# A change to a kernel

A Trainium2 kernel in raw Bass. Each change is traced through the code before it is run; then its result is given, and at the end why.

## The inputs

The reference program's inputs, by name, type and shape:

~~~text
x: float32 [12500, 48]
src: int32 [200000]
dst: int32 [200000]
edge_attr_32: float32 [200000, 32]
edge_attr_48: float32 [200000, 48]
L0_gnn_W1: float32 [128, 128]
L0_gnn_b1: float32 [128]
L0_gnn_W2: float32 [128, 48]
L0_gnn_b2: float32 [48]
L1_gnn_eps: float32 [1]
~~~

## The kernel

This version passes the check below.

~~~python
from contextlib import ExitStack
import concourse.bass as bass
from concourse import mybir
F32 = mybir.dt.float32
I32 = mybir.dt.int32
U32 = mybir.dt.uint32
ALU = mybir.AluOpType
ACT = mybir.ActivationFunctionType
AX = mybir.AxisListType
N = 12500
D = 48
DE = 32
H = 128
E = 200000
P = 128
TILES = 4
GE = P * TILES
UNROLL = 4
WIN = 48
GROUPS = -(-E // (GE * UNROLL)) * UNROLL
ITERS = GROUPS // UNROLL
EPAD = GROUPS * GE
HALVES = GROUPS // 2
GP = GROUPS // 4
BLK = 100
NP = N // BLK
CHUNKS = 10
CB = BLK // CHUNKS
NBANKS = 4
ACCW = P * ITERS
XROWS = N + 1
TROWS = -(-(XROWS + P) // P) * P
NORM_EPS = 1e-5
assert NP * BLK == N and ACCW >= N and GP <= P and CB * D <= GE and WIN + D + DE == P
assert 4 * GE + GROUPS * TILES + TROWS // P * D <= ACCW
def build(nc, x, xT, src_tiles, dst_tiles, dst_groups, e32, e48, w1, w2, b1, b2, eps, ident, iota, center,
          earlier, spare, out):
    ctx = ExitStack()
    with ctx:
        def sb(name, shape, dt=F32):
            return ctx.enter_context(nc.sbuf_tensor(name, shape, dt))
        def pb(name, shape, dt=F32):
            return ctx.enter_context(nc.psum_tensor(name, shape, dt))
        def sem(name):
            return ctx.enter_context(nc.semaphore(name))
        def sems(name, n):
            return [sem(f"{name}{k}") for k in range(n)]
        x1_dram = nc.dram_tensor("x1_dram", (N, D), F32, kind="Internal").ap()
        table = [nc.dram_tensor(f"table{n}_dram", (TROWS, D), F32, kind="Internal").ap() for n in range(2)]
        ident_sb = sb("ident_sb", [P, P])
        iota_sb = sb("iota_sb", [P, WIN])
        center_sb = sb("center_sb", [D, D])
        w1_dst = sb("w1_dst", [D, H])
        w2_sb = sb("w2_sb", [H, D])
        b1_sb = sb("b1_sb", [H, 1])
        b2_sb = sb("b2_sb", [P, D])
        res_scale = sb("res_scale", [P, 1])
        norm_eps = sb("norm_eps", [P, 1])
        zeros = sb("zeros", [D, P])
        ones = sb("ones", [GP, P])
        low = sb("low", [GP, 4])
        high = sb("high", [GP, 4])
        base = sb("base", [GP, 4])
        wide = sb("wide", [GP, 4])
        spread = sb("spread", [GP, GP, 4])
        base_row = sb("base_row", [1, GROUPS], I32)
        n_wide = sb("n_wide", [1, 1])
        n_wide_i = sb("n_wide_i", [1, 1], I32)
        rel = sb("rel", [P, GROUPS + 1, TILES])
        idx = sb("idx", [P, UNROLL, TILES], U32)
        edge = sb("edge", [P, UNROLL, TILES, P])
        e48_sb = sb("e48_sb", [P, UNROLL, TILES, D])
        x_win = sb("x_win", [D, UNROLL, WIN])
        w_edge = sb("w_edge", [P, UNROLL, H])
        edgeT = sb("edgeT", [P, 2, GE])
        hT = sb("hT", [H, 2, GE])
        pre1 = sb("pre1", [P, 2, TILES, D])
        msg = sb("msg", [P, 2, TILES, D])
        acc = [sb("acc0", [D, ACCW]), sb("acc1", [P, ACCW])]
        dst_g = acc[1][0:GP, 0:4 * GE].bitcast(I32)
        dst_t = acc[1][:, 4 * GE:4 * GE + GROUPS * TILES].bitcast(I32)
        zero_table = acc[1][:, 4 * GE + GROUPS * TILES:4 * GE + GROUPS * TILES + TROWS // P * D]
        feats = sb("feats", [NP, BLK, D])
        resid = sb("resid", [NP, BLK, D])
        square = sb("square", [NP, 2, CB, D])
        mean = sb("mean", [NP, BLK])
        var = sb("var", [NP, BLK])
        std = sb("std", [NP, BLK])
        rstd = sb("rstd", [NP, BLK])
        dst_idx = sb("dst_idx", [P, TILES], U32)
        dst_f = sb("dst_f", [P, TILES])
        w_full = sb("w_full", [P, H])
        earlier_sb = sb("earlier_sb", [P, P])
        spare_sb = sb("spare_sb", [P, 1])
        same = sb("same", [P, P])
        same_earlier = sb("same_earlier", [P, P])
        n_earlier = sb("n_earlier", [P, 1])
        to_spare = sb("to_spare", [P, 1])
        target = sb("target", [P, 1], U32)
        addend = sb("addend", [P, D])
        ps_t = [pb(f"ps_t{k}", [P, GE]) for k in range(2)]
        ps_h = [pb(f"ps_h{k}", [H, GE]) for k in range(2)]
        ps_a = pb("ps_a", [WIN, H])
        ps_m = pb("ps_m", [P, TILES, D])
        ps_s = pb("ps_s", [D, WIN])
        ps_nodes = [*ps_t, *ps_h]
        ps_row, ps_merged = ps_t[1][:, 0:P], ps_h[1][:, 0:D]
        s_dst_g = sem("s_dst_g")
        s_dst_t = sem("s_dst_t")
        s_ident = sem("s_ident")
        s_const = sem("s_const")
        s_set = sem("s_set")
        s_spread = sem("s_spread")
        s_wide = sem("s_wide")
        s_windows = sem("s_windows")
        s_n_wide = sem("s_n_wide")
        s_known = sem("s_known")
        s_prologue = sem("s_prologue")
        s_narrow = sem("s_narrow")
        s_general = sem("s_general")
        s_passed = sem("s_passed")
        s_xT = sem("s_xT")
        s_x = sem("s_x")
        s_x1 = sem("s_x1")
        s_out = sem("s_out")
        N_CONST = 14
        def layer_sems(n):
            per_slot = {"idx": 2, "edges": 2, "window": UNROLL, "rows": UNROLL}
            counts = ("onehot", "awin", "stat", "trans", "edgeT", "pre", "h", "msgp", "sum", "msg", "seg", "acc",
                      "nodes", "resid", "square", "var", "std", "norm")
            return {**{w: sems(f"s{n}_{w}", k) for w, k in per_slot.items()}, **{w: sem(f"s{n}_{w}") for w in counts}}
        def general_sems(n):
            counts = ("zeroed", "table", "idx", "edges", "dst", "rows", "trans", "edgeT", "pre", "h", "msgp", "sum",
                      "msg", "row", "same", "merged", "addend", "added", "step")
            return {w: sem(f"g{n}_{w}") for w in counts}
        S0, S1 = layer_sems(0), layer_sems(1)
        G0, G1 = general_sems(0), general_sems(1)
        block = ctx.enter_context(nc.Block())
        def wait_group(eng, s, i, u, back=0):
            if isinstance(i, int) and UNROLL * i + u - back < 0:
                return
            eng.wait_ge(s, i * UNROLL + (u - back + 1))
        def wait_count(eng, s, h, per, n):
            if isinstance(h, int) and per * h + n <= 0:
                return
            eng.wait_ge(s, h * per + n)
        def peeled(eng, body, count=ITERS):
            body(0)
            with eng.Fori(1, count) as i:
                body(i)
        def first_group(i, u):
            return isinstance(i, int) and i == 0 and u == 0
        def by_width(eng, general, windowed):
            eng.wait_ge(s_known, 2)
            wide_groups = eng.value_load(n_wide_i[0:1, 0:1], min_val=0, max_val=GROUPS)
            with eng.If(wide_groups > 0):
                general()
            with eng.Else():
                windowed()
        def store_nodes(sp, S, dram, done):
            nodes = dram.rearrange("(p k) f -> p k f", p=NP)
            for c in range(CHUNKS):
                sp.wait_ge(S["norm"], c + 1)
                sp.dma_start(nodes[:, c * CB:(c + 1) * CB, :], feats[:, c * CB:(c + 1) * CB, :]).then_inc(done, 16)
        @block.sync
        def _(sp):
            def load_idx(done, i, h, slot):
                sp.dma_start(idx[:, slot:slot + 2, :].rearrange("p g t -> p (g t)"),
                             src_tiles[:, bass.ds(i * (UNROLL * TILES) + h * 2 * TILES, 2 * TILES)]).then_inc(done, 16)
            def load_e32(done, half, slot):
                sp.dma_start(edge[:, slot:slot + 2, :, 2 * D:P].rearrange("p g t f -> p (g t) f"),
                             e32[bass.ds(half, 1), :, :].rearrange("a p (t f) -> (a p) t f", f=DE)).then_inc(done, 16)
            def load_e48(done, half, slot):
                sp.dma_start(e48_sb[:, slot:slot + 2, :, :].rearrange("p g t f -> p (g t f)"),
                             e48[bass.ds(half, 1), :, :].rearrange("a p n -> (a p) n")).then_inc(done, 16)
            load_idx(S0["idx"][0], 0, 0, 0)
            sp.dma_start(dst_g, dst_groups).then_inc(s_dst_g, 16)
            load_idx(S0["idx"][1], 0, 1, 2)
            sp.dma_start(dst_t, dst_tiles).then_inc(s_dst_t, 16)
            def loads0(i):
                for u in range(UNROLL):
                    if u % 2 == 0:
                        wait_group(sp, S0["trans"], i, u + 1, back=UNROLL)
                        if not isinstance(i, int):
                            load_idx(S0["idx"][u // 2], i, u // 2, u)
                        load_e32(S0["edges"][u // 2], i * 2 + u // 2, u)
                    wait_group(sp, S0["awin"], i, u, back=UNROLL)
                    first = sp.value_load(base_row[0:1, bass.ds(i * UNROLL + u, 1)], min_val=0, max_val=N - WIN)
                    sp.dma_start(x_win[:, u, :], xT[:, bass.ds(first, WIN)]).then_inc(S0["window"][u], 16)
            def loads1(i):
                for h in range(2):
                    wait_group(sp, S1["sum"], i, 2 * h + 1, back=UNROLL)
                    load_idx(S1["idx"][h], i, h, 2 * h)
                    load_e48(S1["edges"][h], i * 2 + h, 2 * h)
            def windowed():
                peeled(sp, loads0)
                sp.wait_ge(S0["trans"], GROUPS)
                loads1(0)
                store_nodes(sp, S0, x1_dram, s_x1)
                with sp.Fori(1, ITERS) as i:
                    loads1(i)
                store_nodes(sp, S1, out, s_out)
                sp.wait_ge(s_x1, 16 * CHUNKS)
                sp.wait_ge(s_out, 16 * CHUNKS)
            def general_layer(G, n):
                def loads(h):
                    wait_count(sp, G["added"], h, 32 * TILES, 0)
                    sp.dma_start(idx[:, 0:2, :].rearrange("p g t -> p (g t)"),
                                 src_tiles[:, bass.ds(h * 2 * TILES, 2 * TILES)]).then_inc(G["idx"], 16)
                    (load_e48 if n else load_e32)(G["edges"], h, 0)
                sp.wait_ge(G["zeroed"], 1)
                sp.dma_start(table[n].rearrange("(p r) f -> p (r f)", p=P), zero_table).then_inc(G["table"], 16)
                peeled(sp, loads, HALVES)
                sp.wait_ge(G["added"], 16 * TILES * GROUPS)
                sp.wait_ge(G["table"], 16)
                sp.dma_start(resid[:, :, :].rearrange("p k f -> p (k f)"),
                             table[n][0:N, :].rearrange("(p k) f -> p (k f)", p=NP)).then_inc(G["table"], 16)
            def general():
                for u in range(UNROLL):
                    sp.wait_ge(S0["rows"][u], 16 * TILES)
                sp.dma_start(feats[:, :, :].rearrange("p k f -> p (k f)"),
                             x[0:N, :].rearrange("(p k) f -> p (k f)", p=NP)).then_inc(s_x, 16)
                general_layer(G0, 0)
                store_nodes(sp, S0, x1_dram, s_x1)
                sp.wait_ge(s_x1, 16 * CHUNKS)
                general_layer(G1, 1)
                store_nodes(sp, S1, out, s_out)
                sp.wait_ge(s_out, 16 * CHUNKS)
            by_width(sp, general, windowed)
        @block.gpsimd
        def _(pool):
            def gather(cols, rows_of, index, done):
                pool.indirect_dma_start(out=cols, out_offset=None, in_=rows_of,
                                        in_offset=bass.IndirectOffsetOnAxis(ap=index, axis=0)).then_inc(done, 16)
            def gathers(S, rows_of, read, i):
                for u in range(UNROLL):
                    pool.wait_ge(S["idx"][u // 2], i * 16 + 16)
                    wait_group(pool, S[read], i, u, back=UNROLL)
                    pool.sem_inc(s_passed, 1)
                    for t in range(TILES):
                        gather(edge[:, u, t, D:2 * D], rows_of, idx[:, u, t:t + 1], S["rows"][u])
            gathers(S0, x, "trans", 0)
            def windowed():
                with pool.Fori(1, ITERS) as i:
                    gathers(S0, x, "trans", i)
                pool.wait_ge(s_x1, 16 * CHUNKS)
                peeled(pool, lambda i: gathers(S1, x1_dram, "sum", i))
            def general_layer(G, n):
                def steps(h):
                    for u in range(2):
                        pool.wait_ge(G["idx"], h * 16 + 16)
                        wait_count(pool, G["dst"], h, 2, u + 1)
                        pool.sem_inc(s_passed, 1)
                        for t in range(TILES):
                            gather(edge[:, u, t, D:2 * D], x1_dram if n else x, idx[:, u, t:t + 1], G["rows"])
                            if n == 0:
                                gather(edge[:, u, t, 0:D], x, dst_idx[:, t:t + 1], G["rows"])
                        for t in range(TILES):
                            wait_count(pool, G["addend"], h, 2 * TILES, u * TILES + t + 1)
                            pool.sem_inc(s_passed, 1)
                            pool.indirect_dma_start(out=table[n], in_=addend[:, :], in_offset=None, compute_op=ALU.add,
                                                    out_offset=bass.IndirectOffsetOnAxis(ap=target[:, :], axis=0),
                                                    ).then_inc(G["added"], 16)
                pool.wait_ge(G["table"], 16)
                peeled(pool, steps, HALVES)
            def general():
                for u in range(UNROLL):
                    pool.wait_ge(S0["rows"][u], 16 * TILES)
                general_layer(G0, 0)
                pool.wait_ge(s_x1, 16 * CHUNKS)
                general_layer(G1, 1)
            by_width(pool, general, windowed)
        @block.scalar
        def _(act):
            act.dma_start(ident_sb[:, :], ident).then_inc(s_ident, 16)
            for dst, src in ((iota_sb, iota), (w1_dst, w1[0:D, :]), (w2_sb, w2), (b1_sb, b1),
                             (b2_sb, b2.to_broadcast([P, D])), (res_scale, eps.to_broadcast([P, 1])),
                             (center_sb, center), (w_full, w1), (earlier_sb, earlier), (spare_sb, spare)):
                act.dma_start(dst[:, :], src).then_inc(s_const, 16)
            for u in range(UNROLL):
                act.dma_start(w_edge[D:P, u, :], w1[D:P, :]).then_inc(s_const, 16)
            act.dma_start(acc[0][:, 0:N], xT).then_inc(s_xT, 16)
            act.wait_ge(s_const, 16 * N_CONST)
            def steps0(i):
                for u in range(UNROLL):
                    wait_group(act, S0["pre"], i, u, back=2)
                    wait_group(act, S0["trans"], i, u)
                    nc.scalar.activation(edgeT[:, u % 2, :], ps_t[u % 2][:, :], ACT.Copy).then_inc(S0["edgeT"], 1)
                    wait_group(act, S0["msgp"], i, u, back=2)
                    wait_group(act, S0["pre"], i, u)
                    nc.scalar.activation(hT[:, u % 2, :], ps_h[u % 2][:, :], ACT.Relu, bias=b1_sb[:, :]).then_inc(S0["h"], 1)
            def steps1(i):
                for u in range(UNROLL):
                    wait_group(act, S1["seg"], i, u, back=2)
                    wait_group(act, S1["sum"], i, u)
                    nc.scalar.activation(msg[:, u % 2, :, :], pre1[:, u % 2, :, :], ACT.Relu).then_inc(S1["msg"], 1)
            def norm(S, in_psum):
                for c in range(CHUNKS + 1):
                    if c < CHUNKS:
                        if c >= 2:
                            act.wait_ge(S["var"], c - 1)
                        if in_psum:
                            act.wait_ge(S["nodes"], c + 1)
                            centred = ps_nodes[c % NBANKS][0:NP, 0:CB * D].rearrange("p (k f) -> p k f", f=D)
                        else:
                            act.wait_ge(S["resid"], c + 1)
                            centred = resid[:, c * CB:(c + 1) * CB, :]
                        nc.scalar.activation(square[:, c % 2, :, :], centred, ACT.Square).then_inc(S["square"], 1)
                    if c >= 1:
                        b = c - 1
                        act.wait_ge(S["var"], b + 1)
                        nc.scalar.activation(std[:, b * CB:(b + 1) * CB], var[:, b * CB:(b + 1) * CB], ACT.Sqrt,
                                             bias=norm_eps[0:NP, :], scale=1.0 / D).then_inc(S["std"], 1)
            def windowed():
                peeled(act, steps0)
                norm(S0, in_psum=True)
                peeled(act, steps1)
                norm(S1, in_psum=False)
            def general_steps0(h):
                for u in range(2):
                    wait_count(act, G0["trans"], h, 2, u + 1)
                    nc.scalar.activation(edgeT[:, 0, :], ps_t[0][:, :], ACT.Copy).then_inc(G0["edgeT"], 1)
                    wait_count(act, G0["pre"], h, 2, u + 1)
                    nc.scalar.activation(hT[:, 0, :], ps_h[0][:, :], ACT.Relu, bias=b1_sb[:, :]).then_inc(G0["h"], 1)
            def general_steps1(h):
                for u in range(2):
                    wait_count(act, G1["sum"], h, 2, u + 1)
                    nc.scalar.activation(msg[:, 0, :, :], pre1[:, 0, :, :], ACT.Relu).then_inc(G1["msg"], 1)
            def general():
                peeled(act, general_steps0, HALVES)
                norm(S0, in_psum=False)
                peeled(act, general_steps1, HALVES)
                norm(S1, in_psum=False)
            act.wait_ge(s_set, 1)
            by_width(act, general, windowed)
        @block.tensor
        def _(pe):
            pe.wait_ge(s_set, 1)
            pe.wait_ge(s_spread, 1)
            nc.tensor.matmul(ps_t[0][:, 0:GROUPS], lhsT=ones[:, :], rhs=spread[:, :, :].rearrange("p q c -> p (q c)"),
                             start=True, stop=True).then_inc(s_windows, 1)
            pe.wait_ge(s_wide, 1)
            nc.tensor.matmul(ps_t[1][:, 0:4], lhsT=ones[:, :], rhs=wide[:, :], start=True, stop=True).then_inc(s_n_wide, 1)
            pe.wait_ge(s_ident, 16)
            pe.wait_ge(s_const, 16 * N_CONST)
            def sum_messages(S, i, u, back):
                wait_group(pe, S["acc"], i, u, back=back + 1)
                wait_group(pe, S["msg"], i, u, back=back)
                v = (u - back) % UNROLL
                for t in range(TILES):
                    last = nc.tensor.matmul(ps_s[:, :], lhsT=msg[:, v % 2, t, :], rhs=edge[:, v, t, 0:WIN],
                                            start=(t == 0), stop=(t == TILES - 1))
                last.then_inc(S["seg"], 1)
            def output_layer(i, u, back):
                v = (u - back) % UNROLL
                wait_group(pe, S0["msg"], i, u, back=back + 1)
                wait_group(pe, S0["h"], i, u, back=back)
                for t in range(TILES):
                    last = nc.tensor.matmul(ps_m[:, t, :], lhsT=hT[:, v % 2, t * P:(t + 1) * P], rhs=w2_sb[:, :],
                                            start=True, stop=True)
                last.then_inc(S0["msgp"], 1)
            def steps0(i):
                for u in range(UNROLL):
                    pe.wait_ge(S0["window"][u], i * 16 + 16)
                    wait_group(pe, S0["stat"], i, u, back=1)
                    pe.wait_ge(S0["edges"][u // 2], i * 16 + 16)
                    wait_group(pe, S0["onehot"], i, u)
                    wait_group(pe, S0["edgeT"], i, u, back=2)
                    pe.wait_ge(S0["rows"][u], i * (16 * TILES) + 16 * TILES)
                    for t in range(TILES):
                        last = nc.tensor.transpose(ps_t[u % 2][:, t * P:(t + 1) * P], edge[:, u, t, :], ident_sb[:, :])
                    last.then_inc(S0["trans"], 1)
                    nc.tensor.matmul(ps_a[:, :], lhsT=x_win[:, u, :], rhs=w1_dst[:, :], start=True, stop=True).then_inc(S0["awin"], 1)
                    if not first_group(i, u):
                        output_layer(i, u, 1)
                    wait_group(pe, S0["stat"], i, u)
                    wait_group(pe, S0["h"], i, u, back=2)
                    wait_group(pe, S0["edgeT"], i, u)
                    nc.tensor.matmul(ps_h[u % 2][:, :], lhsT=w_edge[:, u, :], rhs=edgeT[:, u % 2, :], start=True, stop=True).then_inc(S0["pre"], 1)
                    if not first_group(i, u):
                        sum_messages(S0, i, u, 1)
            def steps1(i):
                for u in range(UNROLL):
                    wait_group(pe, S1["onehot"], i, u)
                    sum_messages(S1, i, u, 0)
            def to_nodes(S, n, freed):
                pe.wait_ge(S["acc"], GROUPS)
                for c in range(CHUNKS):
                    if c >= NBANKS:
                        pe.wait_ge(S[freed], c - NBANKS + 1)
                    for k in range(CB):
                        first = c * CB + k
                        last = nc.tensor.matmul(ps_nodes[c % NBANKS][0:NP, k * D:(k + 1) * D],
                                                lhsT=acc[n][0:D, first:first + (NP - 1) * BLK + 1:BLK],
                                                rhs=center_sb[:, :], start=True, stop=True)
                    last.then_inc(S["nodes"], 1)
            def windowed():
                peeled(pe, steps0)
                output_layer(ITERS, 0, 1)
                sum_messages(S0, ITERS, 0, 1)
                to_nodes(S0, 0, "norm")
                peeled(pe, steps1)
                to_nodes(S1, 1, "resid")
            def merge_tiles(G, h, u):
                for t in range(TILES):
                    n = u * TILES + t
                    wait_count(pe, G["dst"], h, 2, u + 1)
                    wait_count(pe, G["same"], h, 2 * TILES, n)
                    nc.tensor.transpose(ps_row, dst_f[:, t:t + 1].to_broadcast([P, P]), ident_sb[:, :]).then_inc(G["row"], 1)
                    wait_count(pe, G["addend"], h, 2 * TILES, n)
                    wait_count(pe, G["msg"], h, 2, u + 1)
                    wait_count(pe, G["same"], h, 2 * TILES, n + 1)
                    nc.tensor.matmul(ps_merged, lhsT=same[:, :], rhs=msg[:, 0, t, :], start=True, stop=True).then_inc(G["merged"], 1)
            def general_steps0(h):
                for u in range(2):
                    pe.wait_ge(G0["edges"], h * 16 + 16)
                    wait_count(pe, G0["rows"], h, 64 * TILES, (u + 1) * 32 * TILES)
                    for t in range(TILES):
                        last = nc.tensor.transpose(ps_t[0][:, t * P:(t + 1) * P], edge[:, u, t, :], ident_sb[:, :])
                    last.then_inc(G0["trans"], 1)
                    wait_count(pe, G0["edgeT"], h, 2, u + 1)
                    nc.tensor.matmul(ps_h[0][:, :], lhsT=w_full[:, :], rhs=edgeT[:, 0, :], start=True, stop=True).then_inc(G0["pre"], 1)
                    wait_count(pe, G0["h"], h, 2, u + 1)
                    for t in range(TILES):
                        last = nc.tensor.matmul(ps_m[:, t, :], lhsT=hT[:, 0, t * P:(t + 1) * P], rhs=w2_sb[:, :], start=True, stop=True)
                    last.then_inc(G0["msgp"], 1)
                    merge_tiles(G0, h, u)
            def general_steps1(h):
                for u in range(2):
                    merge_tiles(G1, h, u)
            def general():
                pe.wait_ge(s_known, 2)
                peeled(pe, general_steps0, HALVES)
                peeled(pe, general_steps1, HALVES)
            by_width(pe, general, windowed)
        @block.vector
        def _(dve):
            def linked(s):
                count = [0]
                def link(ins):
                    count[0] += 1
                    ins.then_inc(s, 1)
                    dve.wait_ge(s, count[0])
                return link
            link = linked(s_prologue)
            nc.vector.memset(zeros[:, :], 0.0)
            nc.vector.memset(norm_eps[:, :], NORM_EPS)
            nc.vector.memset(rel[:, GROUPS:GROUPS + 1, :], -1.0)
            link(nc.vector.memset(ones[:, :], 1.0))
            dve.sem_inc(s_set, 1)
            dve.wait_ge(s_dst_g, 16)
            by_group = dst_g.rearrange("p (g e) -> p g e", g=4)
            link(nc.vector.tensor_reduce(low[:, :], by_group, AX.X, ALU.min))
            link(nc.vector.tensor_scalar(base[:, :], low[:, :], float(N - WIN), None, ALU.min))
            dve.wait_ge(s_ident, 16)
            nc.vector.tensor_tensor(spread[:, :, :], ident_sb[0:GP, 0:GP].unsqueeze(2).to_broadcast([GP, GP, 4]),
                                    base[:, :].unsqueeze(1).to_broadcast([GP, GP, 4]), ALU.mult).then_inc(s_spread, 1)
            link(nc.vector.tensor_reduce(high[:, :], by_group, AX.X, ALU.max))
            link(nc.vector.tensor_tensor(high[:, :], high[:, :], base[:, :], ALU.subtract))
            nc.vector.tensor_scalar(wide[:, :], high[:, :], float(WIN), None, ALU.is_ge).then_inc(s_wide, 1)
            dve.wait_ge(s_windows, 1)
            nc.vector.tensor_copy(base_row[:, :], ps_t[0][0:1, 0:GROUPS]).then_inc(s_known, 1)
            dve.wait_ge(s_n_wide, 1)
            link(nc.vector.tensor_reduce(n_wide[:, :], ps_t[1][0:1, 0:4], AX.X, ALU.add))
            nc.vector.tensor_copy(n_wide_i[:, :], n_wide[:, :]).then_inc(s_known, 1)
            dve.wait_ge(s_dst_t, 16)
            link(nc.vector.tensor_tensor(rel[:, 0:GROUPS, :], dst_t.rearrange("p (g t) -> p g t", t=TILES),
                                         ps_t[0][:, 0:GROUPS].unsqueeze(2).to_broadcast([P, GROUPS, TILES]), ALU.subtract))
            dve.wait_ge(s_const, 16 * N_CONST)
            link(nc.vector.tensor_scalar(res_scale[:, :], res_scale[:, :], 2.0, None, ALU.add))
            def onehot(S, i, u, ahead=0):
                wait_group(dve, S["seg"], i, u, back=UNROLL - ahead)
                for t in range(TILES):
                    last = nc.vector.tensor_scalar(edge[:, (u + ahead) % UNROLL, t, 0:WIN], iota_sb[:, :],
                                                   rel[:, bass.ds(i * UNROLL + u + ahead, 1), t], None, ALU.is_equal)
                last.then_inc(S["onehot"], 1)
            def accumulate(S, n, i, u, back):
                first = dve.value_load(base_row[0:1, bass.ds(i * UNROLL + (u - back), 1)], min_val=0, max_val=N - WIN)
                wait_group(dve, S["acc"], i, u, back=back + 1)
                wait_group(dve, S["seg"], i, u, back=back)
                nc.vector.tensor_tensor(acc[n][0:D, bass.ds(first, WIN)], acc[n][0:D, bass.ds(first, WIN)], ps_s[:, :], ALU.add).then_inc(S["acc"], 1)
            def add_b2(done, slot):
                nc.vector.tensor_tensor(msg[:, slot, :, :], ps_m[:, :, :], b2_sb[:, :].unsqueeze(1).to_broadcast([P, TILES, D]),
                                        ALU.add).then_inc(done, 1)
            def offset_messages(i, u, back):
                wait_group(dve, S0["seg"], i, u, back=back + 2)
                wait_group(dve, S0["msgp"], i, u, back=back)
                add_b2(S0["msg"], (u - back) % 2)
            def steps0(i):
                nc.vector.tensor_copy(acc[1][0:D, bass.ds(i * P, P)], zeros[:, :])
                for u in range(UNROLL):
                    wait_group(dve, S0["pre"], i, u, back=UNROLL)
                    wait_group(dve, S0["awin"], i, u)
                    nc.vector.tensor_copy(w_edge[0:WIN, u, :], ps_a[:, :]).then_inc(S0["stat"], 1)
                    onehot(S0, i, u, ahead=1)
                    if not first_group(i, u):
                        offset_messages(i, u, 1)
                        accumulate(S0, 0, i, u, 1)
            def steps1(i):
                for u in range(UNROLL):
                    onehot(S1, i, u, ahead=1)
                    wait_group(dve, S1["msg"], i, u, back=2)
                    dve.wait_ge(S1["edges"][u // 2], i * 16 + 16)
                    dve.wait_ge(S1["rows"][u], i * (16 * TILES) + 16 * TILES)
                    nc.vector.tensor_tensor(pre1[:, u % 2, :, :], edge[:, u, :, D:2 * D], e48_sb[:, u, :, :], ALU.add).then_inc(S1["sum"], 1)
                    if not first_group(i, u):
                        accumulate(S1, 1, i, u, 1)
            def chunk(t, c):
                return t[:, c * CB:(c + 1) * CB]
            def over_features(t):
                return t.unsqueeze(2).to_broadcast([NP, CB, D])
            def norm(S, link, center, in_psum):
                for c in range(CHUNKS + 1):
                    if c < CHUNKS:
                        center(c)
                        dve.wait_ge(S["square"], c + 1)
                        nc.vector.tensor_reduce(chunk(var, c), square[:, c % 2, :, :], AX.X, ALU.add).then_inc(S["var"], 1)
                    if c >= 1:
                        b = c - 1
                        centred = (ps_nodes[b % NBANKS][0:NP, 0:CB * D].rearrange("p (k f) -> p k f", f=D) if in_psum
                                   else resid[:, b * CB:(b + 1) * CB, :])
                        dve.wait_ge(S["std"], b + 1)
                        link(nc.vector.reciprocal(chunk(rstd, b), chunk(std, b)))
                        nc.vector.tensor_tensor(feats[:, b * CB:(b + 1) * CB, :], centred, over_features(chunk(rstd, b)), ALU.mult).then_inc(S["norm"], 1)
            def windowed():
                link = linked(s_narrow)
                def center1(c):
                    dve.wait_ge(S1["nodes"], c + 1)
                    summed = ps_nodes[c % NBANKS][0:NP, 0:CB * D].rearrange("p (k f) -> p k f", f=D)
                    nc.vector.scalar_tensor_tensor(resid[:, c * CB:(c + 1) * CB, :], feats[:, c * CB:(c + 1) * CB, :],
                                                   res_scale[0:NP, :], summed, ALU.mult, ALU.add).then_inc(S1["resid"], 1)
                onehot(S0, 0, 0)
                dve.wait_ge(s_xT, 16)
                peeled(dve, steps0)
                offset_messages(ITERS, 0, 1)
                accumulate(S0, 0, ITERS, 0, 1)
                onehot(S1, 0, 0)
                norm(S0, link, lambda c: None, in_psum=True)
                peeled(dve, steps1)
                accumulate(S1, 1, ITERS, 0, 1)
                dve.wait_ge(s_x1, 16 * CHUNKS)
                norm(S1, link, center1, in_psum=False)
            def general_layer(G, S, n, link):
                per_half = [0]
                def steps(h):
                    count = [0]
                    def step(ins):
                        count[0] += 1
                        ins.then_inc(G["step"], 1)
                        wait_count(dve, G["step"], h, per_half[0], count[0])
                    for u in range(2):
                        dst_of = dst_t[:, bass.ds(h * (2 * TILES) + u * TILES, TILES)]
                        if n == 0:
                            step(nc.vector.tensor_scalar(dst_idx[:, :], dst_of, 0.0, None, ALU.add))
                        nc.vector.tensor_scalar(dst_f[:, :], dst_of, 0.0, None, ALU.add).then_inc(G["dst"], 1)
                        if n == 0:
                            wait_count(dve, G["msgp"], h, 2, u + 1)
                            add_b2(G["msg"], 0)
                        else:
                            dve.wait_ge(G["edges"], h * 16 + 16)
                            wait_count(dve, G["rows"], h, 32 * TILES, (u + 1) * 16 * TILES)
                            nc.vector.tensor_tensor(pre1[:, 0, :, :], edge[:, u, :, D:2 * D], e48_sb[:, u, :, :], ALU.add).then_inc(G["sum"], 1)
                        for t in range(TILES):
                            m = u * TILES + t
                            wait_count(dve, G["dst"], h, 2, u + 1)
                            wait_count(dve, G["row"], h, 2 * TILES, m + 1)
                            nc.vector.tensor_scalar(same[:, :], ps_row, dst_f[:, t:t + 1], None, ALU.is_equal).then_inc(G["same"], 1)
                            wait_count(dve, G["same"], h, 2 * TILES, m + 1)
                            step(nc.vector.tensor_tensor(same_earlier[:, :], same[:, :], earlier_sb[:, :], ALU.mult))
                            step(nc.vector.tensor_reduce(n_earlier[:, :], same_earlier[:, :], AX.X, ALU.add))
                            step(nc.vector.tensor_tensor(to_spare[:, :], spare_sb[:, :], dst_f[:, t:t + 1], ALU.subtract))
                            step(nc.vector.scalar_tensor_tensor(to_spare[:, :], n_earlier[:, :], 0.0, to_spare[:, :], ALU.is_gt, ALU.mult))
                            wait_count(dve, G["added"], h, 32 * TILES, 16 * m)
                            step(nc.vector.tensor_tensor(target[:, :], to_spare[:, :], dst_f[:, t:t + 1], ALU.add))
                            wait_count(dve, G["merged"], h, 2 * TILES, m + 1)
                            nc.vector.tensor_copy(addend[:, :], ps_merged).then_inc(G["addend"], 1)
                    per_half[0] = count[0]
                def center(c):
                    r, f = resid[:, c * CB:(c + 1) * CB, :], feats[:, c * CB:(c + 1) * CB, :]
                    if n == 0:
                        link(nc.vector.tensor_tensor(r, r, f, ALU.add))
                    else:
                        link(nc.vector.scalar_tensor_tensor(r, f, res_scale[0:NP, :], r, ALU.mult, ALU.add))
                    link(nc.vector.tensor_reduce(chunk(mean, c), r, AX.X, ALU.add))
                    link(nc.vector.tensor_scalar(chunk(mean, c), chunk(mean, c), 1.0 / D, None, ALU.mult))
                    nc.vector.tensor_tensor(r, r, over_features(chunk(mean, c)), ALU.subtract).then_inc(S["resid"], 1)
                nc.vector.memset(zero_table, 0.0).then_inc(G["zeroed"], 1)
                peeled(dve, steps, HALVES)
                dve.wait_ge(G["table"], 32)
                norm(S, link, center, in_psum=False)
            def general():
                link = linked(s_general)
                dve.wait_ge(s_x, 16)
                general_layer(G0, S0, 0, link)
                dve.wait_ge(s_x1, 16 * CHUNKS)
                general_layer(G1, S1, 1, link)
            by_width(dve, general, windowed)
def kernel(**inputs):
    import numpy as np
    import concourse.bacc as bacc
    from concourse.bass_utils import run_bass_kernel_spmd
    x, src, dst = (np.asarray(inputs[k]) for k in ("x", "src", "dst"))
    e32, e48 = np.asarray(inputs["edge_attr_32"]), np.asarray(inputs["edge_attr_48"])
    def padded_rows(a, rows, fill):
        out = np.full((rows,) + a.shape[1:], fill, a.dtype)
        out[:a.shape[0]] = a
        return out
    def by_halves(a):
        f = a.shape[1]
        a = padded_rows(a, EPAD, 0).reshape(HALVES, 2, P, TILES * f)
        return np.ascontiguousarray(a.transpose(0, 2, 1, 3)).reshape(HALVES, P, 2 * TILES * f)
    def by_tiles(a, fill):
        a = padded_rows(a, EPAD, fill).reshape(GROUPS, P, TILES)
        return np.ascontiguousarray(a.transpose(1, 0, 2)).reshape(P, GROUPS * TILES)
    arrays = {
        "x": padded_rows(x, XROWS, 0),
        "xT": np.ascontiguousarray(x.T),
        "src_tiles": by_tiles(src, 0).view(np.uint32),
        "dst_tiles": by_tiles(dst, N),
        "dst_groups": padded_rows(dst, EPAD, dst[-1]).reshape(GP, 4 * GE),
        "e32": by_halves(e32),
        "e48": by_halves(e48),
        "w1": np.asarray(inputs["L0_gnn_W1"]),
        "w2": np.asarray(inputs["L0_gnn_W2"]),
        "b1": np.asarray(inputs["L0_gnn_b1"]).reshape(H, 1),
        "b2": np.asarray(inputs["L0_gnn_b2"]).reshape(1, D),
        "eps": np.asarray(inputs["L1_gnn_eps"]).reshape(1, 1),
        "ident": np.eye(P, dtype=np.float32),
        "iota": np.tile(np.arange(WIN, dtype=np.float32), (P, 1)),
        "center": (np.eye(D) - 1.0 / D).astype(np.float32),
        "earlier": np.tril(np.ones((P, P), np.float32), -1),
        "spare": (N + 1 + np.arange(P, dtype=np.float32)).reshape(P, 1),
    }
    nc = bacc.Bacc("TRN2", target_bir_lowering=False, num_devices=1)
    args = [nc.dram_tensor(k, a.shape, mybir.dt.from_np(a.dtype), kind="ExternalInput").ap() for k, a in arrays.items()]
    out = nc.dram_tensor("out", (N, D), F32, kind="ExternalOutput").ap()
    build(nc, *args, out)
    return run_bass_kernel_spmd(nc, [arrays], core_ids=[0]).results[0]["out"]
~~~

## The check

Each version is built for the chip and then run in the instruction-level simulator with its race detector on. The run must end, and the outputs must be finite and agree with the reference within bounds. A version can fail by a data race, a semaphore race, a deadlock, NaN or inf, wrong values, a read of memory that it has not written, or a refusal by the build. The simulator fills memory that was never written with NaN and refuses most reads of bytes that still belong to an earlier tile.

## Change 1, to the kernel above

~~~diff
--- before.py
+++ after.py
@@ -601,6 +601,8 @@
     from concourse.bass_utils import run_bass_kernel_spmd
     x, src, dst = (np.asarray(inputs[k]) for k in ("x", "src", "dst"))
     e32, e48 = np.asarray(inputs["edge_attr_32"]), np.asarray(inputs["edge_attr_48"])
+    o = np.random.RandomState(1).permutation(E)
+    src, dst, e32, e48 = src[o], dst[o], e32[o], e48[o]
     def padded_rows(a, rows, fill):
         out = np.full((rows,) + a.shape[1:], fill, a.dtype)
         out[:a.shape[0]] = a
~~~

### Trace

1. The diff has one hunk, in host code. `o` is a fixed permutation of E=200000, and `src, dst, e32, e48` are all reindexed by it. It alters the contents of `src_tiles`, `dst_tiles`, `dst_groups`, `e32` and `e48`. No shape, buffer, bank, semaphore or instruction changes.

2. Is the edge-to-destination pairing kept? All four arrays take the same `o`, and a sum over edges does not depend on order. Only fp32 rounding moves. The padding fill `dst[-1]` is now an arbitrary node, but still a legal one.

3. Which branch runs? GROUPS=392, ITERS=98, HALVES=196, GP=98. A group of 512 random nodes spans nearly 0..12499, so `high - base >= 48` holds. Group 391 is all padding and normally narrow, so `n_wide` is about 391, within `max_val=GROUPS`. Every engine waits `s_known` 2, reads the same value and takes `general()`. The `base_row` loads sit only in the windowed code. Both branches were already built, so the build sees the same program.

4. Does the prologue leave slots busy? Pool gathers S0 rows into all four `edge` slots first. Both sp and pool wait `S0["rows"][u]` at 64 for each u before reusing `idx` or `edge`. `acc[0]` receives xT, and nothing in `general` touches it.

5. Do the aliases in `acc[1]` collide? `dst_g` has columns 0..2047, `dst_t` 2048..3615 and `zero_table` 3616..8367, below 12544. Windowed writes to `acc[1]` do not run, so `dst_t` survives both layers.

6. Counts, layer 0. `added` gains 8·16=128 per half; sp waits `h*128`, so h=1 loads after 128 and h=195 after 24960. The final wait is 16·4·392=25088=196·128. `rows` gains 8 gathers·16=128 per u; PE waits `h*256+(u+1)*128`. Layer 1 gains 64 per u, and DVE waits `h*128+(u+1)*64`. `step` counts 2·(1+20)=42 per half in layer 0 and 40 in layer 1; `per_half` is set by the peeled body before the loop body is traced. All agree.

7. Can a later gather complete a wait early? Pool needs `dst` for the next u, which DVE issues after `merged` of tile 3. That follows `msg`, hence this u's `rows`. No.

8. Are duplicate destinations handled? Random order can still repeat a node within 128 edges, and the Trainium skill's DMA page warns that a repeated index in one accumulating scatter loses addends. `same[p,q]` is equality and `earlier` is strictly lower, so only the first holder keeps `dst`; the others get `N+1+p`, at most 12628 < TROWS=12672. `same.T @ msg` gives the holder the full sum. Padding node 12500 is a real zero row of `x` and a real row of the table, whose load into `resid` takes only rows 0 to N-1.

9. Do two scatters overlap? DVE waits `added` at `h*128+16*m` before `target`, and writes `addend` after that. Pool waits `addend` m+1. One scatter is therefore in flight, as that page requires for accumulating DMAs. The first waits `G["table"]` 16, after zeroing.

10. Hazards per tile. `ps_row` is rewritten only after `same` n, `ps_merged` after `addend` n, and `same` after DVE has waited `merged` of the previous tile. `dst_f` is rewritten after its last `row`. `dst_idx` is rewritten after `merged`, hence after the gathers that read it. DVE chains go through `step`, needed since same-engine reads are not safe unwaited.

11. PSUM: `ps_t[0]`, `ps_t[1]`, `ps_h[0]`, `ps_h[1]` are each 2 KiB, one bank. ACT's copy of `ps_t[0]` ends (`edgeT`) before PE goes on; `h` guards `ps_h[0]`; `msg` guards `ps_m` before merging. Prologue reads of `ps_t[0]` for `rel` precede `dst`, hence `rows`, hence the transposes. The four `start=True` matmuls into `ps_m` use disjoint columns and accumulate nothing.

12. Deadlock? h=0: idx → DVE `dst` → gathers → PE `trans`, ACT `edgeT`, `pre`, `h`, `msgp` → DVE `msg`, `row`, `same`, `merged`, `addend` → scatter → `added`. Each link precedes the wait on it in its own queue.

13. Node phase: `resid` loads after all of `added`; DVE waits `table` 32, adds `feats`, subtracts the mean and signals `S["resid"]`, which ACT awaits. `square[c%2]` is guarded by `var`. Layer 1 gathers after `s_x1` 160, and its `resid` load follows `store_nodes`, which waited every `norm`. `feats` holds x1 for `res_scale`. The largest count is 196·256=50176; whether a semaphore may count that far is a small remaining doubt.

14. Only the runtime branch changes. The riskiest new access is the serial scatter-add to `table[n]`, closed by `wait_count(dve, G["added"], h, 32 * TILES, 16 * m)` and the spare-row target. No fault found; the forecast is a pass.

Verdict before the run: it passes the check (chance of passing: 88 in 100).

### Result

The version failed with a semaphore race.

~~~text
SemaphoreRace: The program ends on core 0 but no engine of the core is ordered after these semaphore increments. Wait for each on core 0 before the program ends (a plain Pool drain also waits for Pool's own DMAs):
  semaphore $114 s_xT: Activation (I-1133) (incremented it to 16)
~~~

## Trying a fix

The message says that the DMA issued by Activation, `act.dma_start(acc[0][:, 0:N], xT).then_inc(s_xT, 16)`, raises `s_xT` to 16 and that no engine is ordered after this before the program ends. The DMA is issued before any branch. Its only wait, `dve.wait_ge(s_xT, 16)`, stands in the vector engine's `windowed()`. The line `src, dst, e32, e48 = src[o], dst[o], e32[o], e48[o]` spreads nearly every group over far more than `WIN` nodes, so `n_wide` is positive and all engines take `general()`, where `s_xT` has no wait. The program can then end with the load still in flight. A repair can supply a wait for 16 on the general path. The vector engine's `general()` mirrors the windowed wait and leaves that path as it was. The other prologue loads, `S0["rows"]` included, have waits on this path.

~~~diff
--- before.py
+++ after.py
@@ -591,4 +591,5 @@
             def general():
                 link = linked(s_general)
+                dve.wait_ge(s_xT, 16)
                 dve.wait_ge(s_x, 16)
                 general_layer(G0, S0, 0, link)
~~~

The vector engine now waits for `s_xT` at 16 in both branches, so its end is ordered after the load into `acc[0]`. The load depends on nothing in `general()`, so the wait cannot deadlock, and no count or buffer changes. The message names only this semaphore. The remaining risk is a second fault on the general path, such as wrong values, if the output was not compared before this error was raised; the traced counts make that unlikely. Chance of passing: 92 in 100.

The patched version passed the check.

The run confirms that a wait for 16 on `s_xT` in the vector engine's `general()` removes the error and that the outputs agree with the reference; the patched version was not run on a chip. The patch cures the fault for the check and keeps the permutation. Standing before `general_layer(G0, S0, 0, link)`, it also orders the vector engine's layer work after the load, which no result there needs. The end of `general()` would also serve.

## Why change 1 failed

The rule is in the message: for a DMA like this one, some engine must be ordered after its semaphore increment before the program ends. With the destinations in their given order the windowed branch ran, and its own wait met the rule. Nothing in `general()` reads or writes `acc[0]`, so no result there depends on the load.

On a chip. Only the checker objects to this; by the code and the pages no harm to the result on a chip follows (not run).

The trace in hindsight. Step 4 went wrong. It noted "`acc[0]` receives xT, and nothing in `general` touches it" and closed there, as if an unread destination needed no completion wait. Step 3 had already found that all engines take `general()`. Listing the semaphores raised by DMAs before `by_width` would have shown the gap: `s_ident`, `s_const`, `s_dst_g` and `s_dst_t` are waited in the common prologue, and `S0["idx"]` and `S0["rows"]` are followed on the gather path, but before the patch `s_xT` was waited only in `windowed()`.

Step 14's "No fault found" falls with it. Step 12 draws idx → DVE `dst`, though `dst` reads `dst_t` and waits on no `idx`; the absence of a cycle is unaffected, and the patched version ran to its end.

To carry over. When a change of input data flips a runtime branch, list every DMA issued before the branch and check that its semaphore is waited in the common code or on the newly taken side, even where that side never reads the data.
